# A change to a kernel

A Trainium2 kernel in raw Bass. Each change is traced through the code before it is run; then its result is given, and at the end why.

## The inputs

From the reference program:

~~~python
kernel_name = 'mk_xattn_seq_d1_seqx_r2_f32fa6'
~~~

The reference program's inputs, by name, type and shape:

~~~text
x: float32 [2, 2048, 640]
ctx_768: float32 [2, 128, 384]
L0_xattn_Wq: float32 [640, 640]
L0_xattn_Wk: float32 [384, 640]
L0_xattn_Wv: float32 [384, 640]
L0_xattn_Wq_ca: float32 [4, 640]
L0_xattn_Wk_ca: float32 [384, 640]
L0_xattn_Wv_ca: float32 [384, 640]
L0_xattn_Wout: float32 [640, 640]
L0_xattn_b_out: float32 [640]
~~~

## The kernel

This version passes the check below. Parts that the changes do not touch are left out, as marked.

~~~python
import numpy as np
import concourse.bass as bass
from concourse import mybir
from contextlib import ExitStack
F32, F32R = mybir.dt.float32, mybir.dt.float32r
ALU, ACT, AX = mybir.AluOpType, mybir.ActivationFunctionType, mybir.AxisListType
P = 128
B, S, H = 2, 2048, 640
NH, D = 8, 80
CAD = 384
NT = 4
NK = P - NT
SCALE = float(D) ** -0.5
TILES = S // P
KT = H // P
CT = CAD // P
SETS, R = 2, 4
BANK = 512
SLOTS = 32
HALF = H // 2
GROUPS = TILES // 2
G2 = 2 * P
YW = (NT - 1) * NH
YC = 2 * YW + 1
# ... lines 25 to 27 left out
QUADS = SETS * TILES
EW = R * CAD
E_BUFS, HI_BUFS, LO_BUFS = 3, 3, 2
X_BUFS = 3
UNITS = 2 * CT
# ... lines 33 to 39 stand in the diff
def head_pieces():
    return [[(h, max(h * D, j * P) - j * P, min((h + 1) * D, (j + 1) * P) - j * P) for h in range(NH)
             if h * D < (j + 1) * P and (h + 1) * D > j * P] for j in range(KT)]
def head_strips(pieces):
    before = [max([h * D - j * P for j in range(KT) for p in pieces[j] if p[0] == h] + [0]) for h in range(NH)]
    after = [max(P - D - (h * D - j * P) for j in range(KT) for p in pieces[j] if p[0] == h) for h in range(NH)]
    at = [before[0]]
# ... lines 47 to 65 left out
def s_at(j, h):
    k = 1 + h // 3 if h < 6 else 0
    at = mm_at(j, k)[0] + (YW * len(y_left(k - 1, j)) if k else 0)
    return at + (h % 3 if k else h - 6) * NK
def part_order():
    last = [(TILES - 2, 0), (TILES - 2, 1), (TILES - 1, 0), (TILES - 2, 2), (TILES - 1, 1), (TILES - 1, 2)]
# ... lines 72 to 80 stand in the diff
    with ctx:
        def sb(name, shape, dt=F32):
            return ctx.enter_context(nc.sbuf_tensor(name, shape, dt))
        def sem(name):
            return ctx.enter_context(nc.semaphore(name))
        ident = sb("ident", [P, P])
# ... lines 87 to 93 stand in the diff
        with nc.sbuf_tensor("wo_in", [P, KT, H], F32) as wo_in:
            pass
        wo_lo = sb("wo_lo", [P, KT, H], F32R)
# ... lines 97 to 103 stand in the diff
              nc.sbuf_tensor("ns0", [P, 2, CAD], F32) as ns0):
            pass
        mm_lo = sb("mm_lo", [P, MMW], F32R)
        xin = sb("xin", [P, X_BUFS, H])
        ctxT = sb("ctxT", [P, CT, B, P])
        with nc.sbuf_tensor("kT", [P, NH, B * P], F32) as kT:
            pass
        ex = sb("ex", [P, 2, NH, P])
# ... lines 112 to 125 left out
        rinv = sb("rinv", [P, 2, NH])
        rl = sb("rl", [P, CT, NH])
        s2 = sb("s2", [P, CT * NH, NT])
        m2 = sb("m2", [P, CT * NH])
        l2 = sb("l2", [P, CT * NH])
        r2 = sb("r2", [P, CT * NH])
        with nc.sbuf_tensor("xTr", [P, H], F32) as xTr:
# ... lines 133 to 142 stand in the diff
        with (nc.sbuf_tensor("xT_used", [P, H], F32), nc.sbuf_tensor("tmp", [P, YW, NH, 2], F32) as tmp,
              nc.sbuf_tensor("tmp_rest", [P, H - 2 * NH * YW + H], F32), nc.sbuf_tensor("bias", [P, H], F32) as bias):
            pass
        xT_hi = sb("xT_hi", [P, 2, KT, P], F32R)
        xT_lo = sb("xT_lo", [P, 2, KT, P], F32R)
        with nc.sbuf_tensor("wqT", [P, NH, H], F32) as wqT:
            with nc.sbuf_tensor("raw1", [P, KT * SETS, R, P], F32) as raw1:
                pass
            with (nc.sbuf_tensor("wk_in", [P, 2, CT, H], F32) as wk_in,
                  nc.sbuf_tensor("wq_in", [P, KT, H], F32) as wq_in, nc.sbuf_tensor("wqca_in", [NT, H], F32) as wqca_in,
                  nc.sbuf_tensor("v_ca", [B * NT, H], F32) as v_ca):
# ... lines 154 to 160 stand in the diff
        aTs = sb("aTs", [P, SETS, R, CAD], F32R)
        PS = ctx.enter_context(nc.psum_tensor("PS", [P, 8, BANK], F32))
        def flat(first, banks=2):
            return PS[:, first:first + banks, :].rearrange("p b n -> p (b n)")
        PARTS = part_order()
        PART_AT = {part: n for n, part in enumerate(PARTS)}
# ... lines 167 to 170 left out
        def s_ps(T, h):
            k = 1 + h // 3 if h < 6 else 0
            at = (2 * YW + h % 3 * NK) if k else (h - 6) * NK
# ... lines 174 to 176 left out
        def y_ps(T, k):
            at = slot(T, k) * BANK
# ... lines 179 to 181 left out
        def y_to(i, k, lo):
            at = lo * (YW + 1)
# ... lines 184 to 194 left out
        def mm_two(half, j, h):
            at, step = s_at(j, h), s_at(j, h + 1) - s_at(j, h)
            return half[:, at:at + 2 * step].rearrange("p (r k) -> p r k", r=2)[:, :, 0:NK]
        def mm_heads(half, j, k):
            at = s_at(j, (6, 0, 3)[k])
# ... lines 200 to 203 left out
        def y_runs(j):
            runs = []
            for k in range(2):
                at, w = mm_at(j, k + 1)
                if y_left(k, j):
                    runs.append((at, y_left(k, j)))
                if y_right(k, j):
                    runs.append((at + w - YW * len(y_right(k, j)), y_right(k, j)))
            return runs
        YRUNS = [(j, at, hs) for j in range(KT) for at, hs in y_runs(j)]
        def strip(half, j, h):
# ... lines 215 to 223 stand in the diff
            return 2 * (1 - i) if i < OWN else 2 * (i % 2)
        def ns_of(s):
            return (ns0, ns1)[s]
        def x_use(b, phase, i):
            return (2 * b + phase) * TILES + i
        def x_slot(u):
            return xin[:, u % X_BUFS, :]
        def x_loads(u):
# ... lines 232 to 237 stand in the diff
                                                            sem("wout_loaded"))
        wq_in_s = [sem("wq_loaded0"), sem("wq_loaded1")]
        bias_in = sem("bias_loaded")
        wca_ps, wca_made, ctxT_ps, ctxT_made, caT_made = sem("wca_ps"), sem("wca_made"), sem("ctxT_ps"), sem("ctxT_made"), sem("caT_made")
        kT_ps, kT_made, wqT_ps, wqT_made = sem("kT_ps"), sem("kT_made"), sem("wqT_ps"), sem("wqT_made")
        raw_ps, raw1_made, mmh_made, mml_made, ca0_made = sem("raw_ps"), sem("raw1_made"), sem("mmh_made"), sem("mml_made"), sem("ca0_made")
        v_ps, v_made, vca_in = sem("v_ps"), sem("v_made"), sem("vca_in")
        vsh_made, vsl_made, woh_made, wo_made = sem("vsh_made"), sem("vsl_made"), sem("woh_made"), sem("wo_made")
# ... lines 246 to 250 left out
        rinv_made, norm_made = sem("rinv_made"), sem("norm_made")
        ex_out, ex_in = [sem("ex_out0"), sem("ex_out1")], [sem("ex_in0"), sem("ex_in1")]
        ones_made, aTm_zero, aTm_ps, aTm_made, ash_made, as_made = (sem("ones_made"), sem("aTm_zero"), sem("aTm_ps"), sem("aTm_made"),
                                                                    sem("ash_made"), sem("as_made"))
        mx_ps, mx_made, m14_made, mraw_made, asm_made = sem("mx_ps"), sem("mx_made"), sem("m14_made"), sem("mraw_made"), sem("asm_made")
        rowmask_zero, rowmask_made = sem("rowmask_zero"), sem("rowmask_made")
        aT_ps, aTa_made, aTd_made = sem("aT_ps"), sem("aTa_made"), sem("aTd_made")
        sT_ps, e_made, eha_made, ehd_made, elo_made, pv_done = (sem("sT_ps"), sem("e_made"), sem("eha_made"), sem("ehd_made"),
                                                                sem("elo_made"), sem("pv_done"))
        acc_done, ehalf_made = sem("acc_done"), sem("ehalf_made")
        nsa_made, nsd_made, nT_ps, rl_made, tmp_made, s2_made = (sem("nsa_made"), sem("nsd_made"), sem("nT_ps"), sem("rl_made"),
# ... lines 262 to 270 stand in the diff
        stored = [sem("stored0"), sem("stored1")]
        block = ctx.enter_context(nc.Block())
        x_rows = x.rearrange("b s n -> (b s) n")
        out_rows = out.rearrange("b s n -> (b s) n")
        @block.sync
        def _(sp):
            def load_x(u):
# ... lines 278 to 281 left out
                blocks = x_rows[row:row + P, :].rearrange("(i t) (j q k) -> q t j i k", i=4, j=KT, q=4)
# ... lines 283 to 307 left out
            for b in range(B):
# ... lines 309 to 317 left out
                sp.wait_ge(exp_made, 3 * (b + 1) * TILES)
                sp.dma_start(ex_kept[b, TILES - 1], ex[:, (TILES - 1) % 2].rearrange("p h k -> p (h k)")).then_inc(ex_out[(TILES - 1) % 2], 16)
                def load_ex(i):
                    sp.dma_start(ex[:, i % 2].rearrange("p h k -> p (h k)"), ex_kept[b, i]).then_inc(ex_in[i % 2], 16)
                for u in range(2):
                    sp.wait_ge(ex_out[u], (b + 1) * TILES // 2 * 16)
                for u in range(2):
# ... lines 325 to 356 stand in the diff
            nc.gpsimd.memset(ident[:, :], 0.0).then_inc(ident0, 1)
            nc.gpsimd.memset(headmask[:, :, :], 1.0).then_inc(ident0, 1)
            pool.wait_ge(ident0, 3)
            nc.gpsimd.affine_select(out=ident[:, :], in_=ident[:, :], compare_op=ALU.not_equal, fill=1.0, base=0,
                                    pattern=[[-1, P]], channel_multiplier=1).then_inc(ident_made, 1)
            nc.gpsimd.affine_select(out=headmask[:, :, :], in_=headmask[:, :, :], compare_op=ALU.is_ge, fill=0.0, base=0,
                                    pattern=[[P, KT], [-D, NH]], channel_multiplier=1).then_inc(ident0, 1)
            pool.wait_ge(ident0, 4)
            nc.gpsimd.affine_select(out=headmask[:, :, :], in_=headmask[:, :, :], compare_op=ALU.is_gt, fill=0.0, base=D,
# ... lines 366 to 381 stand in the diff
                view = one[:, 0:1]
                for a in range(axes):
                    view = view.unsqueeze(2)
                return view.broadcast_to(shape)
            def g_columns(b):
                nc.gpsimd.tensor_tensor(mm_g(mm_hi), wca[:, :, :, :].rearrange("p j h t -> p j (h t)"), ones([P, KT, NH * NT], 1),
                                        ALU.mult).then_inc(mmgh_made, 1)
# ... lines 389 to 416 left out
            def normalise(b, i):
                T = b * TILES + i
                pool.wait_ge(rinv_made, T + 1)
                nc.gpsimd.tensor_tensor(ex[:, i % 2, :, 0:NK], ex[:, i % 2, :, 0:NK],
                                        rinv[:, i % 2, :].unsqueeze(2).broadcast_to([P, NH, NK]), ALU.mult).then_inc(norm_made, 1)
# ... lines 422 to 433 left out
            pool.wait_ge(vca_in, B * 16)
            z_rows = ybuf[:, :, :, :].rearrange("p i (m t) d -> p i m t d", t=3)
            nc.gpsimd.memset(z_rows[:, :, :, 0, :].bitcast(F32), 0.0).then_inc(z_made, 1)
            nc.gpsimd.memset(aTs[:, 0].bitcast(F32), 0.0).then_inc(aTs_zero, 1)
            for b in range(B):
                normalise(b, 0)
                if b:
# ... lines 441 to 451 stand in the diff
                normalise(b, 2)
                if b == 0:
                    for j in range(KT):
                        pool.wait_ge(woh_made, j + 1)
                        nc.gpsimd.tensor_tensor(wo_lo[:, j, :], wo_in[:, j, :], wo_hi[:, j, :].bitcast(F32), ALU.subtract).then_inc(wo_made, 1)
# ... lines 457 to 484 stand in the diff
        @block.scalar
        def _(act):
            def first_keys(b):
                act.wait_ge(aTm_ps, b + 1)
                act.wait_ge(aTm_zero, b + 1)
                for r in range(R):
                    nc.scalar.activation(aTm[r * SLOTS:r * SLOTS + 16, r, :], PS[r * SLOTS:r * SLOTS + 16, 7 if b else 2, 0:CAD],
                                         ACT.Copy).then_inc(aTm_made, 1)
# ... lines 493 to 496 left out
            for m in range(4 * KT):
                j, h = m // 4, 2 * (m % 4)
                act.wait_ge(raw_ps, m + 1)
                ps = PS[:, m % 8, :].rearrange("p (r b k) -> p r b k", r=2, b=B)
                nc.scalar.activation(mm_two(mm_hi, j, h), ps[:, :, 0, 0:NK], ACT.Copy).then_inc(mmh_made, 1)
                nc.scalar.activation(raw1[:, m // 2, 2 * (m % 2):2 * (m % 2) + 2, :], ps[:, :, 1, :], ACT.Copy).then_inc(raw1_made, 1)
            for b in range(B):
# ... lines 504 to 561 left out
                def quad_exps(p):
# ... lines 563 to 569 left out
                    if p % 2:
                        if p >= HI_BUFS:
                            act.wait_ge(pv_done, N - HI_BUFS + 1)
                        nc.scalar.activation(e_hi[:, p % HI_BUFS, :], flat(sT_bank(p), 3), ACT.Exp, scale=SCALE).then_inc(eha_made, 1)
                def take(s):
                    act.wait_ge(acc_done, b * SETS + s + 1)
                    nc.scalar.activation(ns_of(s)[0:2 * YC, 0, :], PS[0:2 * YC, 6, 0:CAD], ACT.Copy).then_inc(nsa_made, 1)
# ... lines 577 to 596 stand in the diff
                def oT(g):
                    if g:
                        act.wait_ge(out_ps, b * TILES + 2 * g)
# ... lines 600 to 605 stand in the diff
                    nc.scalar.activation(e2[:, g0:g1, :], e2[:, g0:g1, :], ACT.Exp, scale=-1.0).then_inc(e2_made, 1)
                def next_high(n):
                    j, k = n // 3, n % 3
# ... lines 609 to 621 stand in the diff
                    if b + 1 < B:
                        if g == 1:
                            act.wait_ge(raw_in, 3 * KT * 16)
                        for n in range(max(0, 2 * g - 2), 3 * KT if g + 1 == GROUPS else 2 * g):
                            next_high(n)
        @block.vector
        def _(dve):
# ... lines 629 to 672 left out
            for b in range(B):
                def x_blocks(b, i):
                    u = x_use(b, 0, i)
                    if b + i:
                        dve.wait_ge(xTl_made, b * TILES + i)
                    dve.wait_ge(x_in[u % X_BUFS], x_loads(u))
                    nc.vector.transpose(xTr[:, :], x_slot(u)).then_inc(xTr_made, 1)
# ... lines 680 to 820 left out
                def heads_sum(c):
                    ps = PS[:, 5 + c, 0:NH * YC].rearrange("p (h d) -> p h d", h=NH)
                    dve.wait_ge(nT_ps, CT * b + c + 1)
                    nc.vector.reciprocal(rl[:, c, :], ps[:, :, YW]).then_inc(rl_made, 1)
                    dve.wait_ge(rl_made, CT * b + c + 1)
                    for half in range(2):
                        last = nc.vector.tensor_tensor(tmp[:, :, :, half].rearrange("p d h -> p h d"), ps[:, :, half * (YW + 1):half * (YW + 1) + YW],
                                                       rl[:, c, :].unsqueeze(2).broadcast_to([P, NH, YW]), ALU.mult)
                    last.then_inc(tmp_made, 1)
                    dve.wait_ge(tmp_made, CT * b + c + 1)
                    nc.vector.tensor_reduce(s2[:, c * NH:(c + 1) * NH, 1:NT],
                                            tmp[:, :, :, :].rearrange("p (q t) h a -> p q t (h a)", t=NT - 1), AX.X, ALU.add).then_inc(s2_made, 1)
                def soft2(n):
                    g0, g1 = ((0, NH), (NH, CT * NH))[n]
                    dve.wait_ge(s2_made, CT * b + (1, CT)[n])
                    nc.vector.tensor_reduce(m2[:, g0:g1], s2[:, g0:g1, :], AX.X, ALU.min).then_inc(m2_made, 1)
                    dve.wait_ge(m2_made, 2 * b + n + 1)
                    nc.vector.tensor_tensor(e2[:, g0:g1, :], s2[:, g0:g1, :], m2[:, g0:g1].unsqueeze(2).broadcast_to([P, g1 - g0, NT]), ALU.subtract)\
                        .then_inc(s2d_made, 1)
                def probs2(n):
                    g0, g1 = ((0, NH), (NH, CT * NH))[n]
                    dve.wait_ge(e2_made, 2 * b + n + 1)
                    nc.vector.tensor_reduce(l2[:, g0:g1], e2[:, g0:g1, :], AX.X, ALU.add).then_inc(l2_made, 1)
# ... lines 844 to 855 stand in the diff
                        dve.wait_ge(oTh_made, (b * GROUPS + g) * KT + j + 1)
                        nc.vector.tensor_tensor(oT_lo[:, j, :], PS[:, oT_bank(g, j), 0:G2], oT_hi[:, j, :].bitcast(F32), ALU.subtract)\
                            .then_inc(oTl_made, 1)
                def add_x(i):
                    T, u = b * TILES + i, i % 2
                    x = x_slot(x_use(b, 1, i))
                    dve.wait_ge(out_ps, T + 1)
                    dve.wait_ge(xbias, T + 1)
                    if T >= 2:
                        dve.wait_ge(stored[u], (b * GROUPS + i // 2) * 16)
                    nc.vector.tensor_tensor(res[:, u, :].rearrange("p (f n) -> p f n", f=2), PS[:, out_bank(i):out_bank(i) + 2, 0:HALF],
                                            x.rearrange("p (f n) -> p f n", f=2), ALU.add).then_inc(res_made, 1)
# ... lines 868 to 872 left out
                def next_xT():
                    dve.wait_ge(xTr_made, (b + 1) * TILES + 1)
                    dve.wait_ge(xTh_made, (b + 1) * TILES + 1)
                    nc.vector.tensor_tensor(xT_lo[:, 0].rearrange("p k n -> p (k n)"), xTr[:, :],
                                            xT_hi[:, 0].bitcast(F32).rearrange("p k n -> p (k n)"), ALU.subtract).then_inc(xTl_made, 1)
                pT(0)
                take(1)
                pT(1)
# ... lines 881 to 911 stand in the diff
            pe.wait_ge(ident_made, 1)
            pe.wait_ge(ctx_in_s, 16)
            for c in range(CT):
                for b in range(B):
                    last = nc.tensor.transpose(PS[:, 4 + c, b * P:(b + 1) * P], ctx_tok[:, b, c * P:(c + 1) * P], ident[:, :])
                last.then_inc(ctxT_ps, 1)
            def kT_part(h, w, t0, t1):
                ps = PS[0:D, 4 + h // 2, h % 2 * B * P:(h % 2 + 1) * B * P].rearrange("p (b n) -> p b n", b=B)
# ... lines 920 to 928 left out
            for c in range(CT):
                pe.wait_ge(wk_in_s[c], 16)
                for h in range(NH):
                    if c == 0 and h % 2 == 0 and h < 6:
                        pe.wait_ge(ctxT_made, h // 2 + 1)
                    ps = PS[0:D, 4 + h // 2, h % 2 * B * P:(h % 2 + 1) * B * P].rearrange("p (b n) -> p b n", b=B)
# ... lines 935 to 972 left out
            for b in range(B):
# ... lines 974 to 1065 left out
                def sT(p):
# ... lines 1067 to 1077 left out
                    for r in range(R):
# ... lines 1079 to 1085 left out
                        while at < (r + 1) * CAD:
# ... lines 1087 to 1089 left out
                            at = to
                    last.then_inc(sT_ps, 1)
                def pv(p):
# ... lines 1093 to 1121 left out
                    last.then_inc(pv_done, 1)
                def nT(c):
                    for n in range(2 * SETS):
# ... lines 1125 to 1151 stand in the diff
                for p in range(QUADS):
                    if p + 2 < QUADS:
                        sT(p + 2)
                    else:
                        pT(p + 2 - QUADS)
                    pv(p)
                def own_heads():
                    passes = ((vs_hi, pT_hi), (vs_lo, pT_hi), (vs_hi, pT_lo))
                    for n, (vv, pp) in enumerate(passes):
                        if n == 0:
                            pe.wait_ge(vsl_made, (b + 1) * NH)
# ... lines 1163 to 1173 stand in the diff
                                pe.wait_ge(nsa_made, SETS * (b + 1))
                                pe.wait_ge(nsd_made, SETS * (b + 1))
                                nT(0)
# ... lines 1177 to 1183 stand in the diff
                            skip_group_check=True).then_inc(oT_ps, 1)
                def heads_T(g):
                    pe.wait_ge(pTl_made, b * TILES + 2 * g + 2)
                    for j in range(KT):
# ... lines 1188 to 1200 stand in the diff
                        pe.wait_ge(res_made, T if g == 1 and u == 0 else T - 1)
                    else:
                        pe.wait_ge(oTl_made, (b * GROUPS) * KT + (1, KT)[u])
                    for j in range(KT):
                        pe.wait_ge(oTl_made, (b * GROUPS + g) * KT + j + 1)
                        for n, (l, rr) in enumerate(((oT_hi, wo_hi), (oT_hi, wo_lo), (oT_lo, wo_hi))):
                            for f in range(2):
                                last = mul(PS[:, out_bank(2 * g + u) + f, 0:HALF], l[:, j, u * P:(u + 1) * P], rr[:, j, f * HALF:(f + 1) * HALF],
# ... lines 1209 to 1234 stand in the diff
        'L0_xattn_Wout', 'L0_xattn_b_out']
def kernel(**inputs):
    import concourse.bacc as bacc
# ... lines 1238 to 1248 left out
~~~

## The check

Each version is built for the chip and then run in the instruction-level simulator with its race detector on. The run must end, and the outputs must be finite and agree with the reference within bounds. A version can fail by a data race, a semaphore race, a deadlock, NaN or inf, wrong values, a read of memory that it has not written, or a refusal by the build. The simulator fills memory that was never written with NaN and refuses most reads of bytes that still belong to an earlier tile.

## Change 1, to the kernel above

~~~diff
--- before.py
+++ after.py
@@ -33,7 +33,8 @@
 UNITS_B = TILES * UNITS
 V_BANK = (6, 2, 6)
 OWN = 2
-EARLY = 5
+CHUNKS = ((2, 4), (4, 8), (8, 12), (12, 16))
+KEEP = 10
 HERE = 3
 LEFT = ({0: (0, 1), 1: (1,)}, {1: (2, 3), 2: (3,)})
 RIGHT = ({2: (4,), 3: (4, 5)}, {3: (6,), 4: (6, 7)})
@@ -72,9 +73,8 @@
     return [(i, k) for i in range(TILES - 2) for k in range(3)] + last
 def build(nc, x, ctx_in, wq, wk, wv, wqca, wkca, wvca, wout, bout, out):
     pairs = gather_pairs()
-    assert pairs[:EARLY] == [(i, 0) for i in range(EARLY)]
-    early = [n for n, (i, c) in enumerate(pairs) if OWN <= i < EARLY]
-    late = [n for n, (i, c) in enumerate(pairs) if i >= EARLY]
+    assert pairs[:CHUNKS[0][1]] == [(i, 0) for i in range(CHUNKS[0][1])]
+    chunk_pairs = [[n for n, (i, c) in enumerate(pairs) if i0 <= i < i1] for i0, i1 in CHUNKS]
     pieces = head_pieces()
     strip_at, strip_w = head_strips(pieces)
     ctx = ExitStack()
@@ -87,7 +87,9 @@
         one = sb("one", [P, 1])
         headmask = sb("headmask", [P, KT, NH])
         wca = sb("wca", [P, KT, NH, NT])
-        sel = sb("sel", [P, len(pairs), P])
+        with nc.sbuf_tensor("sel_f", [P, len(pairs), P], F32) as sel_f:
+            pass
+        sel = sb("sel", [P, len(pairs), P], F32R)
         with nc.sbuf_tensor("wv_in", [P, 2, CT, H], F32) as wv_in:
             pass
         wo_hi = sb("wo_hi", [P, KT, H], F32R)
@@ -97,7 +99,7 @@
         v_tok = sb("v_tok", [P, B, H])
         vs_hi = sb("vs_hi", [P, strip_w], F32R)
         vs_lo = sb("vs_lo", [P, strip_w], F32R)
-        with nc.sbuf_tensor("e_hi", [P, HI_BUFS, EW], F32R) as e_hi, nc.sbuf_tensor("vcab", [NH * NT, H], F32) as vcab:
+        with nc.sbuf_tensor("e_hi", [P, HI_BUFS, EW], F32R) as e_hi, nc.sbuf_tensor("vcab", [3 * NH * NT, H], F32R) as vcab:
             pass
         mm_hi = sb("mm_hi", [P, MMW], F32R)
         with (nc.sbuf_tensor("e_lo", [P, LO_BUFS, EW], F32R) as e_lo, nc.sbuf_tensor("e2nd", [P, EW], F32) as e2nd,
@@ -133,10 +135,11 @@
             pass
         e2 = sb("e2", [P, CT * NH, NT])
         p2 = sb("p2", [P, CT, NH * NT])
-        p2x = sb("p2x", [P, TILES, NH * NT])
+        p2s = sb("p2s", [P, CT, 3, NH * NT], F32R)
+        p2c = sb("p2c", [NH * NT, BANK])
         with nc.sbuf_tensor("ctx_tok", [P, B, CAD], F32) as ctx_tok:
             pass
-        with (nc.sbuf_tensor("ns1", [P, 2, CAD], F32) as ns1, nc.sbuf_tensor("p2T", [NH * NT, G2], F32) as p2T,
+        with (nc.sbuf_tensor("ns1", [P, 2, CAD], F32) as ns1, nc.sbuf_tensor("p2T", [3 * NH * NT, G2], F32R) as p2T,
               nc.sbuf_tensor("e01", [P, 2, EW], F32) as e01):
             pass
         aTm = sb("aTm", [P, R, CAD], F32R)
@@ -154,7 +157,7 @@
                 pass
         with (nc.sbuf_tensor("pT_hi", [P, NH, G2], F32R) as pT_hi, nc.sbuf_tensor("pT_lo", [P, NH, G2], F32R) as pT_lo,
               nc.sbuf_tensor("oT_hi", [P, KT, G2], F32R) as oT_hi, nc.sbuf_tensor("oT_lo", [P, KT, G2], F32R) as oT_lo,
-              nc.sbuf_tensor("res", [P, 2, H], F32) as res):
+              nc.sbuf_tensor("res", [P, 2, H], F32) as res, nc.sbuf_tensor("exT", [P, NH, G2], F32) as exT):
             pass
         gT = sb("gT", [P, SETS, S], F32R)
         ybuf = sb("ybuf", [P, TILES, 3 * NH // 2, YC], F32R)
@@ -215,9 +218,9 @@
             at = strip_at[h] - (h * D - j * P)
             return half[:, at:at + P]
         def pT_ps_of(i):
-            return flat((0, 2)[i]) if i < OWN else flat(4)
-        def pT_rows(i):
-            return NK if i < OWN else P
+            return flat((0, 2)[i])
+        def last_ex():
+            return e01[:, 0, 0:NH * P]
         def oT_bank(g, j):
             return (4, 0, 1, 6, 7)[j] if g == 0 else 6 + j % 2
         def out_bank(i):
@@ -232,6 +235,7 @@
             return sum(16 if v // TILES % 2 else 64 for v in range(u % X_BUFS, u + 1, X_BUFS))
         raw_kept = nc.dram_tensor("raw_kept", (P, KT * NH, P), F32, kind="Internal").ap()
         ex_kept = nc.dram_tensor("ex_kept", (B, TILES, P, NH * P), F32, kind="Internal").ap()
+        p2_kept = nc.dram_tensor("p2_kept", (B, NH * NT, S), F32, kind="Internal").ap()
         ident0, ident_made, mask_made, sel_made, vs_zero = sem("ident0"), sem("ident_made"), sem("mask_made"), sem("sel_made"), sem("vs_zero")
         dve_zero, ex_zero, aTs_zero = sem("dve_zero"), sem("ex_zero"), sem("aTs_zero")
         wqca_in_s, ctx_in_s, wk_in_s, wkca_in_s, wv_in_s, wout_in_s = (sem("wqca_loaded"), sem("ctx_loaded"), [sem("wk_loaded0"), sem("wk_loaded1"), sem("wk_loaded2")], sem("wkca_loaded"), sem("wv_loaded"),
@@ -262,9 +266,11 @@
                                                                  sem("tmp_made"), sem("s2_made"))
         m2_made, s2d_made, e2_made, l2_made, r2_made, p2_made = (sem("m2_made"), sem("s2d_made"), sem("e2_made"), sem("l2_made"),
                                                                  sem("r2_made"), sem("p2_made"))
-        p2x_ps, p2x_made, px_made = sem("p2x_ps"), sem("p2x_made"), sem("px_made")
+        p2h_made, p2l_made, sel_r = sem("p2h_made"), sem("p2l_made"), sem("sel_r")
+        p2c_ps, p2c_made, p2c_out, image_in, exT_made = sem("p2c_ps"), sem("p2c_made"), sem("p2c_out"), sem("image_in"), sem("exT_made")
+        last_in, last_out = sem("last_in"), sem("last_out")
         raw_out, raw_in, ca1_made, z_made = sem("raw_out"), sem("raw_in"), sem("ca1_made"), sem("z_made")
-        vcab_zero, vcab_in, p2T_made = sem("vcab_zero"), sem("vcab_in"), sem("p2T_made")
+        vcab_zero, vcab_loaded, p2T_made = sem("vcab_zero"), sem("vcab_loaded"), sem("p2T_made")
         pT_ps, pTh_made, pTl_made = sem("pT_ps"), sem("pTh_made"), sem("pTl_made")
         oT_ps, oTh_made, oTl_made = sem("oT_ps"), sem("oTh_made"), sem("oTl_made")
         out_ps, xbias, res_made = sem("out_ps"), sem("xbias"), sem("res_made")
@@ -325,32 +331,63 @@
                     load_ex(u)
                 sp.wait_ge(vca_in, B * 16)
                 sp.wait_ge(vcab_zero, b + 1)
-                for h in range(NH):
-                    sp.dma_start(vcab[h * NT:(h + 1) * NT, h * D:(h + 1) * D], v_tok[NK:P, b, h * D:(h + 1) * D]).then_inc(vcab_in, 16)
-                sp.wait_ge(pT_ps, b * TILES + 1)
-                load_ex(2)
-                sp.wait_ge(pv_done, (b + 1) * QUADS)
-                sp.dma_start(bias[:, :], bout.partition_broadcast(P)).then_inc(bias_in, 16)
-                sp.wait_ge(pT_ps, b * TILES + 2)
-                load_ex(3)
-                for i in range(TILES):
-                    T = b * TILES + i
-                    if i + 4 < TILES:
-                        sp.wait_ge(pT_ps, T + 3)
-                        load_ex(i + 4)
+                sp.wait_ge(vsl_made, (b + 1) * NH)
+                for m, half in enumerate((vs_hi, vs_hi, vs_lo)):
+                    for h in range(NH):
+                        sp.dma_start(vcab[(m * NH + h) * NT:(m * NH + h + 1) * NT, h * D:(h + 1) * D].bitcast(F32),
+                                     half[NK:P, strip_at[h]:strip_at[h] + D].bitcast(F32)).then_inc(vcab_loaded, 16)
+                def load_blocks(i):
+                    for q in range(4):
+                        sp.dma_start(ex[q * 32:(q + 1) * 32, i % 2].rearrange("t h (i k) -> t h i k", i=4),
+                                     ex_kept[b, i].rearrange("(i t) (h q k) -> q t h i k", i=4, h=NH, q=4)[q]).then_inc(ex_in[i % 2], 16)
+                def image_rows(g):
+                    n = next(n for n, (i0, i1) in enumerate(CHUNKS) if i0 <= 2 * g < i1)
+                    sp.wait_ge(p2c_out, (b * len(CHUNKS) + n + 1) * 16)
+                    sp.wait_ge(exT_made, b * (TILES - OWN) + 2 * g)
+                    sp.dma_start(exT[NK:P, :, :], p2_kept[b, :, g * G2:(g + 1) * G2].rearrange("(h t) n -> t h n", t=NT)).then_inc(image_in, 16)
+                def keep_image(n):
+                    i0, i1 = CHUNKS[n]
+                    sp.wait_ge(p2c_made, b * len(CHUNKS) + n + 1)
+                    sp.dma_start(p2_kept[b, :, i0 * P:i1 * P], p2c[:, 0:(i1 - i0) * P]).then_inc(p2c_out, 16)
+                def store(i):
+                    T = b * TILES + i
                     sp.wait_ge(res_made, T + 1)
                     sp.dma_start(out_rows[T * P:(T + 1) * P, :], res[:, i % 2, :]).then_inc(stored[i % 2], 16)
                     if i + X_BUFS < TILES or b + 1 < B:
                         load_x(x_use(b, 1, i) + X_BUFS)
-                    if i == 0 and b + 1 < B:
+                for i in range(OWN):
+                    sp.wait_ge(pT_ps, OWN * b + i + 1)
+                    load_blocks(OWN + i)
+                sp.wait_ge(elo_made, (b + 1) * QUADS)
+                sp.dma_start(last_ex(), ex_kept[b, TILES - 1]).then_inc(last_in, 16)
+                sp.dma_start(bias[:, :], bout.partition_broadcast(P)).then_inc(bias_in, 16)
+                keep_image(0)
+                sp.wait_ge(norm_made, (b + 1) * TILES)
+                sp.dma_start(ex_kept[b, TILES - 1], last_ex()).then_inc(last_out, 16)
+                image_rows(1)
+                for g in range(GROUPS):
+                    if g + 2 < GROUPS:
+                        if 2 * g + 6 == TILES:
+                            sp.wait_ge(last_out, (b + 1) * 16)
+                        load_blocks(2 * g + 4)
+                        load_blocks(2 * g + 5)
+                    store(2 * g)
+                    if g == 0 and b + 1 < B:
                         sp.wait_ge(raw_out, KT * 16)
                         sp.wait_ge(nT_ps, CT * (b + 1))
                         for j in range(KT):
                             for k, (h0, h1) in enumerate(((6, 8), (0, 3), (3, 6))):
                                 sp.dma_start(mm_heads(mm_lo, j, k).bitcast(F32), raw_kept[:, j * NH + h0:j * NH + h1, 0:NK]).then_inc(raw_in, 16)
+                    store(2 * g + 1)
+                    if g + 1 < GROUPS - 1:
+                        if g < len(CHUNKS) - 1:
+                            keep_image(g + 1)
+                        image_rows(g + 2)
             for u in range(2):
                 sp.wait_ge(stored[u], B * TILES // 2 * 16)
                 sp.wait_ge(ex_out[u], B * TILES // 2 * 16)
+            sp.wait_ge(last_out, B * 16)
+            sp.wait_ge(p2c_out, B * len(CHUNKS) * 16)
         @block.gpsimd
         def _(pool):
             nc.gpsimd.memset(one[:, :], 1.0).then_inc(ident0, 1)
@@ -366,16 +403,16 @@
                                     pattern=[[-P, KT], [D, NH]], channel_multiplier=-1).then_inc(mask_made, 1)
             for half in (vs_hi, vs_lo):
                 nc.gpsimd.memset(half[:, :].bitcast(F32), 0.0).then_inc(vs_zero, 1)
-            nc.gpsimd.memset(sel[:, :, :], 1.0).then_inc(sel_made, 1)
+            nc.gpsimd.memset(sel_f[:, :, :], 1.0).then_inc(sel_made, 1)
             pool.wait_ge(sel_made, 1)
             for n, (i, c) in enumerate(pairs):
                 base = (CAD - 1) * P * i - (S - 1) * P * c
-                nc.gpsimd.affine_select(out=sel[:, n, :], in_=sel[:, n, :], compare_op=ALU.is_ge, fill=0.0, base=base,
+                nc.gpsimd.affine_select(out=sel_f[:, n, :], in_=sel_f[:, n, :], compare_op=ALU.is_ge, fill=0.0, base=base,
                                         pattern=[[CAD - 1, P]], channel_multiplier=-(S - 1)).then_inc(sel_made, 1)
             pool.wait_ge(sel_made, 1 + len(pairs))
             for n, (i, c) in enumerate(pairs):
                 base = (CAD - 1) * P * i - (S - 1) * P * c
-                nc.gpsimd.affine_select(out=sel[:, n, :], in_=sel[:, n, :], compare_op=ALU.is_gt, fill=0.0,
+                nc.gpsimd.affine_select(out=sel_f[:, n, :], in_=sel_f[:, n, :], compare_op=ALU.is_gt, fill=0.0,
                                         base=(S - 1) - base, pattern=[[-(CAD - 1), P]],
                                         channel_multiplier=S - 1).then_inc(sel_made, 1)
             def ones(shape, axes):
@@ -441,11 +478,13 @@
                     pool.wait_ge(oT_ps, b * GROUPS * KT)
                     for u in range(2):
                         pool.wait_ge(stored[u], b * GROUPS * 16)
-                    nc.gpsimd.memset(z_rows[:, 0:TILES // 2, :, 0, :].bitcast(F32), 0.0).then_inc(z_made, 1)
+                    nc.gpsimd.memset(z_rows[:, 0:KEEP, :, 0, :].bitcast(F32), 0.0).then_inc(z_made, 1)
                 pool.wait_ge(vs_zero, 2)
                 value_strips(b)
                 normalise(b, 1)
                 if b == 0:
+                    pool.wait_ge(sel_made, 1 + 2 * len(pairs))
+                    nc.gpsimd.tensor_tensor(sel[:, :, :], sel_f[:, :, :], ones([P, len(pairs), P], 1), ALU.mult).then_inc(sel_r, 1)
                     pool.wait_ge(wout_in_s, 16)
                     for j in range(KT):
                         nc.gpsimd.tensor_tensor(wo_hi[:, j, :], wo_in[:, j, :], ones([P, H], 0), ALU.mult).then_inc(woh_made, 1)
@@ -457,28 +496,19 @@
                 for i in range(3, TILES - 1):
                     normalise(b, i)
                 pool.wait_ge(sc_ps, 3 * (b + 1) * TILES)
-                nc.gpsimd.memset(vcab[:, :], 0.0).then_inc(vcab_zero, 1)
-                def gathered(i):
-                    T = b * TILES + i
-                    pool.wait_ge(ex_in[i % 2], (b * GROUPS + i // 2 + 1) * 16)
-                    if i + 1 == TILES:
-                        normalise(b, i)
-                        pool.wait_ge(norm_made, (b + 1) * TILES)
-                    pool.wait_ge(p2x_made, 2 * b + (1 if i < EARLY else 2))
-                    nc.gpsimd.tensor_tensor(ex[:, i % 2, :, NK:P], p2x[:, i, :].rearrange("p (h t) -> p h t", h=NH), ones([P, NH, NT], 1),
-                                            ALU.mult).then_inc(px_made, 1)
+                nc.gpsimd.memset(vcab[:, :].bitcast(F32), 0.0).then_inc(vcab_zero, 1)
                 def add_bias(i):
                     u = x_use(b, 1, i)
                     pool.wait_ge(x_in[u % X_BUFS], x_loads(u))
                     nc.gpsimd.tensor_tensor(x_slot(u), x_slot(u), bias[:, :], ALU.add).then_inc(xbias, 1)
-                for i in range(OWN, 4):
-                    gathered(i)
+                pool.wait_ge(last_in, (b + 1) * 16)
+                pool.wait_ge(rinv_made, (b + 1) * TILES)
+                nc.gpsimd.tensor_tensor(last_ex().rearrange("p (h k) -> p h k", h=NH)[:, :, 0:NK], last_ex().rearrange("p (h k) -> p h k", h=NH)[:, :, 0:NK],
+                                        rinv[:, (TILES - 1) % 2, :].unsqueeze(2).broadcast_to([P, NH, NK]), ALU.mult).then_inc(norm_made, 1)
                 pool.wait_ge(bias_in, (b + 1) * 16)
                 pool.wait_ge(oT_ps, (b * GROUPS + 1) * KT)
                 for i in range(TILES):
                     add_bias(i)
-                    if i + 4 < TILES:
-                        gathered(i + 4)
                     if b == 0 and i == 3:
                         g_columns(1)
                         y_columns(1)
@@ -577,20 +607,24 @@
                 for p in range(QUADS):
                     quad_exps(p)
                 def pT(i):
-                    T, n = b * TILES + i, pT_rows(i)
-                    act.wait_ge(pT_ps, T + 1)
-                    if i >= 2:
+                    T = b * TILES + i
+                    if i < OWN:
+                        act.wait_ge(pT_ps, OWN * b + i + 1)
+                        nc.scalar.activation(pT_hi[0:NK, :, i % 2 * P:(i % 2 + 1) * P], pT_ps_of(i)[0:NK].rearrange("p (h n) -> p h n", h=NH),
+                                             ACT.Copy).then_inc(pTh_made, 1)
+                    else:
+                        act.wait_ge(image_in, (b * (GROUPS - 1) + i // 2) * 16)
                         act.wait_ge(oT_ps, (b * GROUPS + i // 2) * KT)
-                    nc.scalar.activation(pT_hi[0:n, :, i % 2 * P:(i % 2 + 1) * P], pT_ps_of(i)[0:n].rearrange("p (h n) -> p h n", h=NH),
-                                         ACT.Copy).then_inc(pTh_made, 1)
+                        nc.scalar.activation(pT_hi[:, :, i % 2 * P:(i % 2 + 1) * P], exT[:, :, i % 2 * P:(i % 2 + 1) * P], ACT.Copy).then_inc(pTh_made, 1)
                 def take_p2T():
-                    act.wait_ge(p2x_ps, 2 * b + 1)
-                    nc.scalar.activation(p2T[:, :], PS[0:NH * NT, 5, 0:G2], ACT.Copy).then_inc(p2T_made, 1)
-                def take_p2x(n):
-                    i0, i1, bank, at = ((OWN, EARLY, 5, G2), (EARLY, TILES, 7, 0))[n]
-                    act.wait_ge(p2x_ps, 2 * b + n + 1)
-                    nc.scalar.activation(p2x[:, i0:i1].rearrange("p i n -> p (i n)"), PS[:, bank, at:at + (i1 - i0) * 32], ACT.Copy)\
-                        .then_inc(p2x_made, 1)
+                    act.wait_ge(p2c_ps, b * len(CHUNKS) + 1)
+                    nc.scalar.activation(p2T[:, :], PS[0:3 * NH * NT, 5, 0:G2], ACT.Copy).then_inc(p2T_made, 1)
+                def take_p2c(n):
+                    (i0, i1), (bank, at) = CHUNKS[n], ((5, G2), (4, 0), (5, 0), (4, 0))[n]
+                    act.wait_ge(p2c_ps, b * len(CHUNKS) + n + 1)
+                    if b or n:
+                        act.wait_ge(p2c_out, (b * len(CHUNKS) + n) * 16)
+                    nc.scalar.activation(p2c[:, 0:(i1 - i0) * P], PS[0:NH * NT, bank, at:at + (i1 - i0) * P], ACT.Copy).then_inc(p2c_made, 1)
                 pT(0)
                 pT(1)
                 take(1)
@@ -600,6 +634,8 @@
                     for j in range(KT):
                         act.wait_ge(oT_ps, (b * GROUPS + g) * KT + j + 1)
                         nc.scalar.activation(oT_hi[:, j, :], PS[:, oT_bank(g, j), 0:G2], ACT.Copy).then_inc(oTh_made, 1)
+                        if g == 1 and j == 2:
+                            take_p2c(1)
                 def soft2(n):
                     act.wait_ge(s2d_made, 2 * b + n + 1)
                     g0, g1 = ((0, NH), (NH, CT * NH))[n]
@@ -609,13 +645,15 @@
                     nc.scalar.activation(mm_heads(mm_hi, j, k), mm_heads(mm_lo, j, k).bitcast(F32), ACT.Copy).then_inc(mmh_made, 1)
                 soft2(0)
                 take_p2T()
-                take_p2x(0)
+                take_p2c(0)
                 for g in range(GROUPS):
                     oT(g)
+                    if g == 1:
+                        take_p2c(2)
+                    if g == 2:
+                        take_p2c(3)
                     if g + 1 < GROUPS:
                         pT(2 * g + 2)
-                        if g == 1:
-                            take_p2x(1)
                         pT(2 * g + 3)
                     if g == 0:
                         soft2(1)
@@ -844,12 +882,24 @@
                     dve.wait_ge(l2_made, 2 * b + n + 1)
                     nc.vector.reciprocal(r2[:, g0:g1], l2[:, g0:g1]).then_inc(r2_made, 1)
                     dve.wait_ge(r2_made, 2 * b + n + 1)
-                    nc.vector.tensor_tensor(p2[:, :, :].rearrange("p c (h t) -> p (c h) t", t=NT)[:, g0:g1, :], e2[:, g0:g1, :],
-                                            r2[:, g0:g1].unsqueeze(2).broadcast_to([P, g1 - g0, NT]), ALU.mult).then_inc(p2_made, 1)
+                    c0, c1 = g0 // NH, g1 // NH
+                    rep = r2[:, g0:g1].unsqueeze(2).broadcast_to([P, g1 - g0, NT])
+                    nc.vector.tensor_tensor(p2[:, c0:c1, :].rearrange("p c (h t) -> p (c h) t", t=NT), e2[:, g0:g1, :], rep, ALU.mult)\
+                        .then_inc(p2_made, 1)
+                    dve.wait_ge(p2_made, 2 * b + n + 1)
+                    for m in (0, 2):
+                        nc.vector.tensor_copy(p2s[:, c0:c1, m, :], p2[:, c0:c1, :]).then_inc(p2h_made, 1)
+                    dve.wait_ge(p2h_made, 2 * (2 * b + n + 1))
+                    nc.vector.tensor_tensor(p2s[:, c0:c1, 1, :], p2[:, c0:c1, :], p2s[:, c0:c1, 0, :].bitcast(F32), ALU.subtract).then_inc(p2l_made, 1)
+                def blocks_T(i):
+                    loads = b * (TILES // 2 - 1) * 64 + (b + 1) * 16 + i // 2 * 64
+                    dve.wait_ge(ex_in[i % 2], loads)
+                    nc.vector.transpose(exT[:, :, i % 2 * P:(i % 2 + 1) * P], ex[:, i % 2]).then_inc(exT_made, 1)
                 def pT(i):
-                    T, n = b * TILES + i, pT_rows(i)
+                    T = b * TILES + i
                     dve.wait_ge(pTh_made, T + 1)
-                    nc.vector.tensor_tensor(pT_lo[0:n, :, i % 2 * P:(i % 2 + 1) * P], pT_ps_of(i)[0:n].rearrange("p (h n) -> p h n", h=NH),
+                    n, ps = (NK, pT_ps_of(i)[0:NK].rearrange("p (h n) -> p h n", h=NH)) if i < OWN else (P, exT[:, :, i % 2 * P:(i % 2 + 1) * P])
+                    nc.vector.tensor_tensor(pT_lo[0:n, :, i % 2 * P:(i % 2 + 1) * P], ps,
                                             pT_hi[0:n, :, i % 2 * P:(i % 2 + 1) * P].bitcast(F32), ALU.subtract).then_inc(pTl_made, 1)
                 def oT(g):
                     for j in range(KT):
@@ -881,31 +931,37 @@
                 heads_sum(0)
                 soft2(0)
                 probs2(0)
+                blocks_T(2)
+                blocks_T(3)
                 for g_ in range(GROUPS):
                     oT(g_)
                     if g_ + 1 < GROUPS:
                         pT(2 * g_ + 2)
-                    elif b + 1 < B:
-                        dve.wait_ge(px_made, (b + 1) * (TILES - OWN))
-                        x_blocks(b + 1, 0)
+                        pT(2 * g_ + 3)
+                    if g_ == 0:
+                        heads_sum(1)
+                        heads_sum(2)
+                        soft2(1)
                     add_x(2 * g_)
                     if g_ == 0:
-                        heads_sum(1)
-                    if g_ + 1 < GROUPS:
-                        pT(2 * g_ + 3)
-                    if g_ == 0:
-                        heads_sum(2)
-                        soft2(1)
+                        probs2(1)
+                        add_x(1)
                     if b + 1 < B:
                         for n in range(max(0, 2 * g_ - 2), 3 * KT if g_ + 1 == GROUPS else 2 * g_):
                             next_low(n)
                         if g_ + 4 == GROUPS:
+                            dve.wait_ge(last_out, (b + 1) * 16)
                             first_keys(b + 1)
                         if g_ + 1 == GROUPS:
+                            dve.wait_ge(p2c_out, (b + 1) * len(CHUNKS) * 16)
+                            x_blocks(b + 1, 0)
                             next_xT()
-                    add_x(2 * g_ + 1)
-                    if g_ == 0:
-                        probs2(1)
+                    if g_ + 2 < GROUPS:
+                        dve.wait_ge(pTl_made, b * TILES + 2 * g_ + 4)
+                        blocks_T(2 * g_ + 4)
+                        blocks_T(2 * g_ + 5)
+                    if g_:
+                        add_x(2 * g_ + 1)
         @block.tensor
         def _(pe):
             mul = nc.tensor.matmul
@@ -1125,27 +1181,26 @@
                         last = nc.tensor.transpose(PS[:, 5 + c, n * 2 * YC:(n + 1) * 2 * YC], ns_of(n // 2)[0:2 * YC, n % 2, c * P:(c + 1) * P],
                                                    ident[0:2 * YC, 0:2 * YC])
                     last.then_inc(nT_ps, 1)
-                def gather(ns, n):
-                    i0, bank, first = ((OWN, 5, G2), (EARLY, 7, 0))[n]
-                    for m in ns:
-                        i, c = pairs[m]
-                        at = first + (i - i0) * 32
-                        last = mul(PS[:, bank, at:at + 32], sel[:, m, :], p2[:, c, :], skip_group_check=True,
-                                   start=(m == 0 or pairs[m - 1][0] != i), stop=(m + 1 == len(pairs) or pairs[m + 1][0] != i))
-                    last.then_inc(p2x_ps, 1)
+                def gather(n):
+                    (i0, i1), (bank, first) = CHUNKS[n], ((5, G2), (4, 0), (5, 0), (4, 0))[n]
+                    if n >= 2:
+                        pe.wait_ge(p2c_made, b * len(CHUNKS) + n - 1)
+                    blocks = sorted({pairs[m][1] for m in chunk_pairs[n]})
+                    for c in blocks:
+                        ms = [m for m in chunk_pairs[n] if pairs[m][1] == c]
+                        at, w = first + (pairs[ms[0]][0] - i0) * P, len(ms) * P
+                        for lo in range(2):
+                            last = mul(PS[0:NH * NT, bank, at:at + w], p2s[:, c, lo, :], sel[:, ms[0]:ms[-1] + 1, :].rearrange("p m n -> p (m n)"),
+                                       skip_group_check=True, start=(n > 0 and c == blocks[0] and lo == 0), stop=(c == blocks[-1] and lo == 1))
+                    last.then_inc(p2c_ps, 1)
                 def pT(i):
-                    T, n = b * TILES + i, pT_rows(i)
-                    if i < OWN:
-                        pe.wait_ge(ex_in[i], (b * GROUPS + 1) * 16)
-                        if i == 0:
-                            pe.wait_ge(e_made, (b + 1) * QUADS - 1)
-                        else:
-                            pe.wait_ge(eha_made, (b + 1) * QUADS // 2)
+                    pe.wait_ge(ex_in[i], (b * (TILES // 2 - 1) * 4 + b + 1) * 16)
+                    if i == 0:
+                        pe.wait_ge(e_made, (b + 1) * QUADS - 1)
                     else:
-                        pe.wait_ge(px_made, b * (TILES - OWN) + i - OWN + 1)
-                        pe.wait_ge(pTl_made, T)
+                        pe.wait_ge(eha_made, (b + 1) * QUADS // 2)
                     for h in range(NH):
-                        last = nc.tensor.transpose(pT_ps_of(i)[0:n, h * P:(h + 1) * P], ex[:, i % 2, h, 0:n], ident[:, :])
+                        last = nc.tensor.transpose(pT_ps_of(i)[0:NK, h * P:(h + 1) * P], ex[:, i % 2, h, 0:NK], ident[:, :])
                     last.then_inc(pT_ps, 1)
                 sT(0)
                 sT(1)
@@ -1163,11 +1218,11 @@
                             pe.wait_ge(pTh_made, b * TILES + 2)
                             pe.wait_ge(pTl_made, b * TILES + 1)
                         if n == 2:
-                            pe.wait_ge(sel_made, 1 + 2 * len(pairs))
-                            pe.wait_ge(p2_made, 2 * b + 1)
-                            mul(PS[0:NH * NT, 5, 0:G2], p2[:, 0, :], sel[:, 0:OWN, :].rearrange("p i n -> p (i n)"), start=True, stop=True,
-                                skip_group_check=True)
-                            gather(early, 0)
+                            pe.wait_ge(sel_r, 1)
+                            pe.wait_ge(p2l_made, 2 * b + 1)
+                            mul(PS[0:3 * NH * NT, 5, 0:G2], p2s[:, 0].rearrange("p m n -> p (m n)"), sel[:, 0:OWN, :].rearrange("p i n -> p (i n)"),
+                                start=True, stop=True, skip_group_check=True)
+                            gather(0)
                             pe.wait_ge(pTl_made, b * TILES + 2)
                         for j in range(KT):
                             if n == 0 and j == 3:
@@ -1177,7 +1232,7 @@
                             for k, (h, c0, c1) in enumerate(pieces[j]):
                                 mul(PS[:, oT_bank(0, j), 0:G2], strip(vv, j, h)[0:NK], pp[0:NK, h, :], start=(n == 0 and k == 0), stop=False,
                                     skip_group_check=True)
-                    pe.wait_ge(vcab_in, (b + 1) * NH * 16)
+                    pe.wait_ge(vcab_loaded, (b + 1) * 3 * NH * 16)
                     pe.wait_ge(p2T_made, b + 1)
                     for j in range(KT):
                         mul(PS[:, oT_bank(0, j), 0:G2], vcab[:, j * P:(j + 1) * P], p2T[:, :], start=False, stop=True,
@@ -1188,13 +1243,14 @@
                         pe.wait_ge(oTl_made, (b * GROUPS + g) * KT + j - 1)
                         if g == 1 and j < 2:
                             pe.wait_ge(tmp_made, CT * b + 2 + j)
-                        if g == 2 and j == 1:
-                            pe.wait_ge(p2x_made, 2 * b + 2)
                         for n, (vv, pp) in enumerate(((vs_hi, pT_hi), (vs_lo, pT_hi), (vs_hi, pT_lo))):
                             for k, (h, c0, c1) in enumerate(pieces[j]):
                                 last = mul(PS[:, 6 + j % 2, 0:G2], strip(vv, j, h), pp[:, h, :],
                                            start=(n == 0 and k == 0), stop=(n == 2 and k + 1 == len(pieces[j])))
                         last.then_inc(oT_ps, 1)
+                        if g == 1 and j == 2:
+                            pe.wait_ge(p2l_made, 2 * b + 2)
+                            gather(1)
                 def output(g, u):
                     T = b * TILES + 2 * g + u
                     if g:
@@ -1209,26 +1265,17 @@
                                            start=(j == 0 and n == 0), stop=(j == KT - 1 and n == 2))
                     last.then_inc(out_ps, 1)
                 own_heads()
-                pe.wait_ge(oTl_made, b * GROUPS * KT + 1)
-                pT(2)
                 pe.wait_ge(wo_made, KT)
                 output(0, 0)
                 nT(1)
                 nT(2)
-                pT(3)
                 output(0, 1)
                 for g in range(1, GROUPS):
                     heads_T(g)
-                    if g + 1 < GROUPS:
-                        pT(2 * g + 2)
-                    if g == 1:
-                        pe.wait_ge(p2_made, 2 * b + 2)
-                        pe.wait_ge(oTl_made, (b * GROUPS + g) * KT + 4)
-                        gather(late, 1)
+                    if g < 3:
+                        gather(g + 1)
                     output(g, 0)
-                    if g + 1 < GROUPS:
-                        pT(2 * g + 3)
-                    elif b + 1 < B:
+                    if g + 1 == GROUPS and b + 1 < B:
                         first_keys(b + 1)
                     output(g, 1)
 _INS = ['x', 'ctx_768', 'L0_xattn_Wq', 'L0_xattn_Wk', 'L0_xattn_Wv', 'L0_xattn_Wq_ca', 'L0_xattn_Wk_ca', 'L0_xattn_Wv_ca',
~~~

### Trace

1. Inventory of the diff.
 - Constants: `EARLY` goes; `CHUNKS` and `KEEP = 10` arrive.
 - `sel` becomes F32R, made from a temporary `sel_f`. `vcab` and `p2T` grow to 96 rows of F32R.
 - `p2x` is replaced by `p2s` and `p2c`. `exT` joins the `pT_hi…res` group. DRAM gains `p2_kept`.
 - Semaphores: `p2h/p2l/p2c_*`, `image_in`, `exT_made`, `last_in`, `last_out`, `sel_r`, `vcab_loaded`.
 - Sync: block loads into `ex`, image stores and loads, tile 15 through `e01`.
 - Pool: the re-zero covers `0:KEEP`; `gathered` goes; tile 15 is normalised in `last_ex()`.
 - Scalar, vector: `pT(i)` for i ≥ 2 reads `exT`; `take_p2c`; `blocks_T`.
 - Tensor: `gather(n)` in banks 5 and 4; only `pT(0)` and `pT(1)` remain.

2. Pair lists. Token n maps to block floor(383n/2047 / 128). Tile 4 ends at 119.6, so c=0. Tile 5 spans 119.7 to 143.5 and has two pairs; tile 10 spans 239.5 to 263.2 and has two. Chunk 1 is (4,0),(5,0) and (5,1),(6,1),(7,1): indices 4-5 and 6-8, contiguous. Its columns are 0:256 and 128:512. Chunk 3 is 512 wide, one bank. The assert on `pairs[:4]` holds.

3. Do the `start` flags spoil a sum? `gather(0)` has start False, after the p2T matmul with start True on rows 0-95 of bank 5. By the Trainium skill's PSUM page, `first_mm` clears the whole bank on the written quadrants, so columns 256:512 have clear bits: lo=0 overwrites, lo=1 adds. In chunk 1, the c=1 matmul adds at 128:256 and overwrites at 256:512. Both give the intended sum.

4. Bank reuse. `out_bank` gives 2, 0, then 0/2, so banks 4 and 5 are not output banks. `gather(1)` (bank 4) follows `heads_T(1)` j=2, whose wait is `oTl_made` ≥ KT+1, past the drain of `oT_bank(0,0)=4`. `gather(2)` waits for `p2c_made` 4b+1, `gather(3)` for 4b+2: the last readers of banks 5 and 4. `nT(0)` in bank 5 was consumed before `p2l_made`.

5. Hi/lo products. `p2s` rows are hi, lo, hi (m=0,1,2). `vcab` rows are `(vs_hi, vs_hi, vs_lo)`. The products are hi·hi, lo·hi, hi·lo. The count 3·8·16 per batch matches `vcab_loaded`.

6. Could sync, scalar and tensor lock up in batch 0? `take_p2c(1)` needs `gather(1)`, which needs `p2l_made` 2, from `probs2(1)`. That needs `soft2(1)` on scalar, after `pT(2)` and `pT(3)`, which need `image_in` 16. `image_rows(1)` needs `p2c_out` 16 (`take_p2c(0)`, earlier on scalar) and `exT_made` 2 (`blocks_T(2)`, `(3)`, before `oT(0)` on vector). The DVE trip g_=0 needs `out_ps` 1 and `nT(1)`, `nT(2)`, all issued before `heads_T(1)`. Middle trip g=3: `image_rows(5)` falls in chunk 2 (8..12 holds 10), so `p2c_out` 3; `keep_image(3)` is issued at g=2. No cycle.

7. Counts on `ex_in`: a batch adds 16 once and 64 for each of 7 block loads per slot. `pT(i)` on tensor waits (28b+b+1)·16; `blocks_T(2)` waits 448b+16(b+1)+64. These agree.

8. Overwriting `exT`: `blocks_T(4)` waits for `pTl_made` ≥ 4, after both readers. Rows NK:P come later, since `image_rows` waits for `exT_made` 2g; `pT` on scalar waits for the image. Is `ex` overwritten early? `load_blocks(2g+4)` follows `image_rows(g+1)`, whose wait is `exT_made` 2g+2. Ordered.

9. `last_ex()`. With X the base of `ns1`: `ns1` takes 3072 B, `p2T` 1024, so `e01[:,0,0:1024]` is X+4096..X+8192. It overlaps `aTm` (to X+6144) and `xT_hi[:,0]`. `tmp` starts at X+6144+2560 = X+8704, clear of it. `first_keys(b+1)` on vector waits for `last_out`. `xTr` (2560 B) overlaps `p2c`, which starts 384+384+1152 = 1920 B in; `x_blocks` waits for all four `p2c_out`. Closed by those waits.

10. Now `exT` and `ybuf`. `wqT`'s context has ended, so the group and `gT` start at one base Y. The group in floats: `pT_hi` 2048, `pT_lo` 2048, `oT_hi` 1280, `oT_lo` 1280, `res` 1280, `exT` 2048, in all 9984. `gT` is 2·2048 = 4096 floats, then `ybuf` begins. The group therefore covers 9984−4096 = 5888 floats of `ybuf`. One tile of `ybuf` is 12·49 = 588 floats (YW=24, YC=49). Ten tiles are 5880. The last 8 floats, 32 bytes per partition, fall in tile 10. Every size is a multiple of 32 bytes, so ordinary rounding puts no gap there. Before the change the group reached 7936−4096 = 3840 floats, 6.5 tiles, and the re-zero covered 8.

11. Which `ybuf` bytes are these? Tile 10, row 0, elements 0..7. `z_rows` splits rows as `(m t)`, t=3, and zeroes t=0, so row 0 is a zero row. In batch 1 the memset is `z_rows[:, 0:KEEP, :, 0, :]`, tiles 0..9. Tile 10 is not re-zeroed. The batch-0 memset over all tiles precedes `exT`.

12. Who wrote the 8 floats last? `exT[:, 7, 248:256]`, by `blocks_T(15)` of batch 0, plus the image DMA on partitions 124-127. No printed line writes a t=0 row except the memsets; the writer `y_to` is left out, but its rows would not otherwise need these memsets. The `pv` operand slices are left out too; the zero rows exist only as padding in its stationary operand, and outputs of `2*YC` rows span two row widths. So batch 1's `pv` for tile 10 should read 8 floats that are still `exT`.

13. Is it a race instead? Batch 0's `blocks_T(2)` follows `heads_sum(0)`, which waits for `nT_ps`, after all `pv`. Batch 1's reads come much later. The accesses are ordered; the bytes are simply another tensor's. If allowed, the values are softmax weights, finite and about 1/128, adding small errors to the second softmax of batch 1.

14. Weighing. Flags, counts and semaphores close. The residue in tile 10 is on every schedule: `KEEP = 10` is short by 8 floats. It is met in batch 1 as a read through `ybuf` of bytes last written as `exT`, before any output comparison. The forecast is a stale-tile read, with wrong values as the alternative if such a read is let through.

Verdict before the run: it reads memory that it has not written, or goes out of bounds (chance of passing: 12 in 100).

### Result

The version read memory that it had not written, or went out of bounds.

~~~text
RuntimeError: Attempt to read data for sbuf tensor ybuf (id: 79) accessed memory that's potentially conflicting with
  - exT (line 160, 
~~~

## Trying a fix

Steps 10 to 14 found this fault. The message, cut after "line 160,", names that `ybuf` read and `exT`: `KEEP = 10` leaves tile 10's eight floats unzeroed. The repair must zero tile 10 again in batch 1; `KEEP` has no other printed use.

~~~diff
--- before.py
+++ after.py
@@ -35,5 +35,5 @@
 OWN = 2
 CHUNKS = ((2, 4), (4, 8), (8, 12), (12, 16))
-KEEP = 10
+KEEP = 11
 HERE = 3
 LEFT = ({0: (0, 1), 1: (1,)}, {1: (2, 3), 2: (3,)})
~~~

With 11 tiles the memset covers 6468 floats, past the 5888 that the group reaches. It stays one instruction with one `z_made` increment, and its waits already follow the last use of `exT`. The remaining risk is in left-out lines: other columns of `ybuf` tiles 8 and 9 that batch 1 may not rewrite, or a later race that the stopped run hid. A pass is more likely than not. Chance of passing: 77 in 100.

The patched version passed the check.

The run confirms that re-zeroing tile 10 cures the fault; it also clears, in the simulator, the feared tiles 8 and 9 and a hidden race. No run was made on a chip. "the memset covers 6468 floats" is false: that is the span of 11 tiles, and the memset writes four of twelve rows in each, 2156 floats. The patch gives up no part of the change.

## Why change 1 failed

The rule is the checker's: bytes last written through one tensor may not, in most reads, be read through another that shares their place. The padding rows of `ybuf` that the group overwrites meet it in batch 1 only where the second memset restores them. Before the change, its eight tiles spanned 4704 floats, 864 more than the group reached. A chip would probably be harmed too (not run): if `pv` reads these rows as step 12 infers, it would multiply leftovers of `exT` where the kernel relies on zeros.

The trace in hindsight. The forecast was right. Steps 10 to 12 decided it, and the results settle that these bytes are read through `ybuf` and that one more tile is enough.

Step 6 is false in one value: "so `p2c_out` 3". The wait of `image_rows(5)` in batch 0 is (0+2+1)·16 = 48, three increments of 16. The same step's "needs `out_ps` 1" omits `add_x(1)`, which waits for 2; `output(0, 1)` also precedes `heads_T(1)`, so nothing blocks.

Step 12 infers the reader from left-out `pv` and `y_to`. Step 13's "about 1/128" and the small errors are a guess, not run.

To carry over. When a group grows that shares space with a buffer whose zero rows every batch needs, recount in elements how far the group now reaches and check that the re-zeroing restores every zero row within that reach; here each tile begins with a zero row, so the reach is rounded up to whole tiles.
